# A change to a kernel

A Trainium2 kernel in raw Bass. Each change is traced through the code before it is run; then its result is given, and at the end why.

## The inputs

From the reference program:

~~~python
kernel_name = 'mk_conv_attn_hybrid_d4_conv_nchw128_5daa79'
~~~

The reference program's inputs, by name, type and shape:

~~~text
x: float32 [4, 128, 48, 48]
L0_conv_ln1_g: float32 [128]
L0_conv_ln1_b: float32 [128]
L0_conv_in_proj_w: float32 [512, 128]
L0_conv_conv_w: float32 [256, 1, 3, 3]
L0_conv_conv_b: float32 [256]
L0_conv_x_proj_w: float32 [4, 40, 256]
L0_conv_dt_w: float32 [4, 256, 8]
L0_conv_dt_b: float32 [4, 256]
L0_conv_A_logs: float32 [4, 256, 16]
L0_conv_Ds: float32 [4, 256]
L0_conv_outn_g: float32 [256]
L0_conv_outn_b: float32 [256]
L0_conv_out_proj_w: float32 [128, 256]
L1_conv_w_off: float32 [27, 128, 3, 3]
L1_conv_b_off: float32 [27]
L1_conv_weight: float32 [128, 128, 3, 3]
L1_conv_gamma: float32 [128]
L1_conv_beta: float32 [128]
L1_conv_run_mean: float32 [128]
L1_conv_run_var: float32 [128]
L2_attn_tok_W: float32 [128, 128]
L2_attn_tok_b: float32 [128]
L2_attn_ln1_g: float32 [8, 128]
L2_attn_ln1_b: float32 [8, 128]
L2_attn_Wq: float32 [8, 128, 128]
L2_attn_bq: float32 [8, 128]
L2_attn_Wk: float32 [8, 128, 128]
L2_attn_bk: float32 [8, 128]
L2_attn_Wv: float32 [8, 128, 128]
L2_attn_bv: float32 [8, 128]
L2_attn_Wo: float32 [8, 128, 128]
L2_attn_bo: float32 [8, 128]
L2_attn_ln2_g: float32 [8, 128]
L2_attn_ln2_b: float32 [8, 128]
L2_attn_W1: float32 [8, 128, 512]
L2_attn_b1: float32 [8, 512]
L2_attn_W2: float32 [8, 512, 128]
L2_attn_b2: float32 [8, 128]
L2_attn_proj: float32 [8, 44, 16]
L2_attn_enc_lin_W: float32 [128, 10]
L2_attn_enc_lin_b: float32 [10]
L2_attn_dec_lin_W: float32 [10, 128]
L2_attn_dec_lin_b: float32 [128]
L2_ffn_gate_w: float32 [64, 128]
L2_ffn_gate_b: float32 [64]
L2_ffn_weight1: float32 [64, 129, 512]
L2_ffn_weight2: float32 [64, 513, 128]
L3_attn_qkv_w: float32 [384, 128]
L3_attn_qkv_b: float32 [384]
L3_attn_out_w: float32 [128, 128]
L3_attn_out_b: float32 [128]
L3_ffn_gate_w: float32 [64, 128]
L3_ffn_gate_b: float32 [64]
L3_ffn_weight1: float32 [64, 129, 512]
L3_ffn_weight2: float32 [64, 513, 128]
~~~

## The kernel

This version passes the check below. Parts that the changes do not touch are left out, as marked.

~~~python
import numpy as np
import concourse.bass as bass
from concourse import mybir
from contextlib import ExitStack
F32 = mybir.dt.float32
BF16 = mybir.dt.bfloat16
I32 = mybir.dt.int32
U32 = mybir.dt.uint32
ALU = mybir.AluOpType
ACT = mybir.ActivationFunctionType
AX = mybir.AxisListType
B, C, HH, WW = 4, 128, 48, 48
L = HH * WW
T = B * L
CH = 384
class Op:
    def __init__(self, q):
        self.q, self.used, self.value, self.sem = q, False, 0, None
class Dma:
    def __init__(self, sem, value):
        self.sem, self.value, self.used = sem, value, True
class Queue:
    def __init__(self, core, name):
        self.core, self.name, self.items, self.last = core, name, [], None
    def wait(self, *producers):
# ... lines 26 to 33 left out
    def __call__(self, fn, *producers):
        self.wait(*producers)
# ... lines 36 to 41 left out
    def dma(self, sem, out, in_, *producers, **kw):
        self.wait(*producers)
        sem.count += 16
        d = Dma(sem.handle, sem.count)
        self.items.append((lambda e: e.dma_start(out, in_, **kw), d))
        return d
    def gather(self, sem, out, table, idx, *producers):
        self.wait(*producers)
# ... lines 50 to 75 left out
class DmaSem:
    def __init__(self, handle):
        self.handle, self.count = handle, 0
class Core:
    def __init__(self, nc, name, shared):
        self.nc, self.name, self.shared = nc, name, shared
        self.ctx = ExitStack()
        self.pe, self.v, self.s, self.g, self.sy = (Queue(self, n) for n in ("pe", "v", "s", "g", "sy"))
        self.queues = [self.pe, self.v, self.s, self.g, self.sy]
        self.dmas = []
    def sb(self, name, shape, dt=F32):
        return self.ctx.enter_context(self.nc.sbuf_tensor(f"{self.name}_{name}", shape, dt))
    def ps(self, name, shape, dt=F32):
        return self.ctx.enter_context(self.nc.psum_tensor(f"{self.name}_{name}", shape, dt))
    def dsem(self, name):
        d = DmaSem(self.shared.enter_context(self.nc.semaphore(f"{self.name}_{name}")))
        self.dmas.append(d)
        return d
    def finish(self):
# ... lines 95 to 99 left out
        for q in self.queues:
            q.count()
            s = self.shared.enter_context(self.nc.semaphore(f"{self.name}_{q.name}"))
            sems.append(s)
# ... lines 104 to 107 left out
        PLAYED.append(list(zip(self.queues, sems)))
# ... lines 109 to 118 left out
def mm(pe, out, lhsT, rhs, start, stop, *producers):
    return pe(lambda e: e.matmul(out, lhsT, rhs, start=start, stop=stop, skip_group_check=True), *producers)
def layer0(nc, sems, A, X, K):
    k = Core(nc, "a", sems)
    pe, v, s, g, sy = k.pe, k.v, k.s, k.g, k.sy
    CS = 768
    N = 16
    load = k.dsem("load")
    lx = k.dsem("lx")
# ... lines 128 to 153 left out
    t1 = k.sb("t1", [128, CH])
    t2 = k.sb("t2", [128, 2, CH])
# ... lines 156 to 160 left out
    pM = k.ps("pM", [128, 1, 512])
    for b in range(B):
        sy.dma(lx, X[:, b * L:(b + 1) * L], A["x"][b])
    cl = None
    for dst, src in ((w_in[:, :], A["a_in"]), (w_x[:, :, :, :], A["a_x"]), (w_dt[:, :, :], A["a_dt"]),
                     (col[:, :], A["a_col"]), (w_o[:, :, :], A["a_o"]), (al[:, :, :, :], A["a_al"]),
                     (sel0[:, :], A["sel0"])):
        cl = s.dma(load, dst, src)
# ... lines 169 to 175 left out
            cd.append(v(lambda e, h=h, t=t: e.tensor_scalar(cdiag[:, h, t, :], K["ident"], convw[:, h, t:t + 1],
                                                            None, ALU.mult), cl))
# ... lines 178 to 265 left out
    def back(b):
        bb = b % 2
        for c in range(6):
            cc = slice(c * CH, (c + 1) * CH)
# ... lines 270 to 297 left out
            xs = X[:, b * L + c * CH:b * L + (c + 1) * CH]
# ... lines 299 to 308 left out
    def proj(u):
# ... lines 310 to 313 left out
        for q in range(2):
# ... lines 315 to 334 left out
            r2 = v(lambda e, qs=qs: e.tensor_tensor(sp[64:96, 3, :], sp[64:96, 3, :], stk[64:96, ub, qs],
# ... lines 336 to 391 left out
    def unit(ui, u):
# ... lines 393 to 421 left out
        for n in range(N):
# ... lines 423 to 444 left out
            for h in range(2):
# ... lines 446 to 449 left out
                sc = v(scan, ea_[h], dbs[h])
# ... lines 451 to 492 left out
def layer1(nc, sems, A, X, K):
    k = Core(nc, "b", sems)
    pe, v, s, g, sy = k.pe, k.v, k.s, k.g, k.sy
    NT = L // 128
    ident = K["ident"]
    tab = [nc.dram_tensor(f"b_tab{b}", (49 * 49, 512), F32, kind="Internal").ap() for b in range(B)]
    tv = [t.rearrange("(y x) (q c) -> y x q c", y=49, q=4) for t in tab]
    load = k.dsem("load")
# ... lines 501 to 522 left out
    for dst, src in ((w_off[:, :, :], A["b_off"]), (w_c[:, :, :], A["b_w"]), (col[:, :], A["b_col"]),
                     (boff[:, :], A["b_boff"]), (base[:, :, :], A["b_base"])):
        cl = s.dma(load, dst, src)
    z = v(lambda e: e.memset(zero[:, :], 0.0))
    xp0 = v(lambda e: e.memset(xpad[:, :, :], 0.0))
    tb = k.dsem("tab")
# ... lines 529 to 539 left out
    bnr = v(lambda e: e.tensor_tensor(bn[:, 2:3], col[:, 1:2], bn[:, 1:2], ALU.subtract), q2)
    st = {"T": [None, None], "TT": None, "xpad": xp0, "F": None, "off": None, "wt": None,
          "idx": [None, None], "wq": [None, None], "Q": None}
    tsem = [k.dsem(f"t{b}") for b in range(B)]
    def prepare(b):
# ... lines 545 to 556 left out
        for dy in range(2):
            for dx in range(2):
                d = sy.dma(tsem[b], tv[b][1 - dy:49 - dy, 1 - dx:49 - dx, 2 * dy + dx, :].rearrange("y x c -> x y c"),
                           TT[:, :, :], ev)
        st["TT"] = d
        xr = s(lambda e: e.activation(xpad[:, 1:49, 1:49], X[:, b * L:(b + 1) * L].rearrange("p (a b) -> p a b", b=48),
                                      ACT.Copy), st["xpad"])
        for c in range(6):
            for t in range(9):
                dy, dx = t // 3, t % 3
                m = mm(pe, pF[0:27, 0:CH].rearrange("p (a b) -> p a b", b=48), w_off[:, t, :],
                       xpad[:, 8 * c + dy:8 * c + dy + 8, dx:dx + 48], t == 0, t == 8, xr, cl, st["F"])
            o = s(lambda e, c=c: e.activation(off[:, c * CH:(c + 1) * CH], pF[0:27, 0:CH], ACT.Identity,
                                              bias=boff[:, :]), m, st["off"])
            st["F"] = o
        st["xpad"] = m
        for j in range(NT):
            m = pe(lambda e, j=j: e.transpose(pQ[:, j * 27:(j + 1) * 27], off[:, j * 128:(j + 1) * 128],
                                              ident[0:27, 0:27]), o, st["Q"])
# ... lines 576 to 580 left out
        for a in range(2):
            last = v(lambda e, a=a: e.tensor_tensor(j9(w[a]), j9(base[:, a, :]), pq[:, :, 9 * a:9 * a + 9], ALU.add),
                     m, cl, last)
        e_ = s(lambda e: e.activation(j9(w[9]), pq[:, :, 18:27], ACT.Exp, scale=-1.0), last)
        st["Q"] = e_
        last = v(lambda e: e.tensor_scalar(w[9], w[9], 1.0, None, ALU.add), e_)
        last = v(lambda e: e.reciprocal(w[9], w[9]), last)
# ... lines 588 to 613 left out
        last = v(lambda e: e.tensor_scalar(w[4], w[2], 49.0, 50.0, ALU.mult, ALU.add), last)
        ir = v(lambda e: e.tensor_tensor(idx[:, bb, :], w[4], w[3], ALU.add), last, st["idx"][bb])
        st["wt"] = ir
        return wr, ir, [d, bz]
    gs = [k.dsem(f"g{i}") for i in range(3)]
# ... lines 619 to 626 left out
    for b in range(B):
        wr, ir, td = nxt
        bb = b % 2
        for j in range(NT):
            gi, di = n % 3, n % 2
            for t in range(9):
                gd = g.gather(gs[gi], gath[:, gi, t, :], tab[b], idx[:, bb, j * 9 + t:j * 9 + t + 1], ir, td, gfree[gi])
            dg = v(lambda e, di=di, bb=bb, j=j: e.tensor_tensor(
                diag[:, di, :, :], ident.unsqueeze(1).broadcast_to([128, 36, 128]),
                wq[:, bb, j * 9:(j + 1) * 9, :].rearrange("p t q -> p (t q)").unsqueeze(2).broadcast_to([128, 36, 128]),
                ALU.mult), wr, dfree[di])
            evs = []
            for t in range(9):
                pi = ng % 3
                for q_ in range(4):
                    m = mm(pe, pS[:, pi, (t % 4) * 128:(t % 4 + 1) * 128], gath[:, gi, t, q_ * 128:(q_ + 1) * 128],
                           diag[:, di, t * 4 + q_, :], q_ == 0, q_ == 3, gd, dg, pfree[pi])
                if t in (3, 7, 8):
                    t0, nt = 4 * (t // 4), t % 4 + 1
                    eng = s
                    evs.append(s(lambda e, pi=pi, di=di, t0=t0, nt=nt: e.activation(
                        S[:, di, t0:t0 + nt, :], pS[:, pi, 0:nt * 128].rearrange("p (t c) -> p t c", c=128),
                        ACT.Copy), m, sfree[di]))
                    pfree[pi] = evs[-1]
                    ng += 1
            gfree[gi] = dfree[di] = m
            for t in range(9):
                m = mm(pe, pO[:, 0:128], w_c[:, t, :], S[:, di, t, :], t == 0, t == 8, evs, ofree)
            sfree[di] = m
            c0 = b * L + j * 128
            ofree = s(lambda e, c0=c0: e.activation(X[:, c0:c0 + 128], pO[:, 0:128], ACT.Relu, scale=bn[:, 0:1],
                                                    bias=bn[:, 2:3]), m, bnr, st["xpad"])
            n += 1
            if j == 5 and b + 1 < B:
                nxt = prepare(b + 1)
        st["idx"][bb] = gd
        st["wq"][bb] = dg
    k.finish()
def run_tasks(tasks, threads):
    tasks = list(tasks)
    live = [None] * len(threads)
    while tasks or any(live):
        for n, th in enumerate(threads):
            if live[n] is None and tasks:
                live[n] = tasks.pop(0)(th)
            if live[n] is not None:
                try:
                    next(live[n])
# ... lines 675 to 683 stand in the diff
    pe, v, s = k.pe, k.v, k.s
    pa, pb = th.pa[:, 0:CH], th.pb[:, 0:CH]
    m = mm(pe, pa, K["j128"], x, True, True, *producers)
    yield
    c = v(lambda e: e.tensor_tensor(cen, x, pa, ALU.subtract), m)
    q = s(lambda e: e.activation(sq, cen, ACT.Square), c)
    yield
    m = mm(pe, pb, K["j128"], sq, True, True, q)
    r = s(lambda e: e.activation(sq, pb, ACT.Ln, bias=K["eps5"]), m)
    r = s(lambda e: e.activation(sq, sq, ACT.Exp, scale=-0.5), r)
    yield
    r = v(lambda e: e.tensor_tensor(cen, cen, sq, ALU.mult), r)
    if affine:
        r = v(lambda e: e.tensor_scalar(out, cen, affine[0], affine[1], ALU.mult, ALU.add), r)
    th.op = r
def layer2a(nc, sems, A, X, K):
    k = Core(nc, "c", sems)
    pe, v, s, g, sy = k.pe, k.v, k.s, k.g, k.sy
    NH, M, EPS, RATIO = 8, 44, 1e-4, 44 ** -0.5
    NF = NH * M
    FC = ((0, 128), (128, 256), (256, 352))
    ident = K["ident"]
    scr = nc.dram_tensor("c_scr", (B, 128, L), F32, kind="Internal").ap()
    cl_s = k.dsem("cl")
    wl_s = [k.dsem("w0"), k.dsem("w1")]
    sc_s = k.dsem("scr")
# ... lines 710 to 736 stand in the diff
        cl = s.dma(cl_s, dst, src)
    for b in range(B):
        sc = sy.dma(sc_s, scr[b], X[:, b * L:(b + 1) * L])
    on = v(lambda e: e.memset(ones[:, :], 1.0))
    on = v(lambda e: e.memset(V[:, :, 128:129], 1.0))
# ... lines 742 to 749 stand in the diff
        return W[:, i % 2, a:a + n]
    def wcol(i, n):
        return W[:, i % 2, 1536 + NF + n:1536 + NF + n + 1]
# ... lines 753 to 794 stand in the diff
                cs = g(lambda e: e.tensor_tensor(t0, t0, sincos[:, 1, c * CH:(c + 1) * CH], ALU.mult), a, m)
                r = v(lambda e: e.tensor_tensor(t1, pa, sincos[:, 0, c * CH:(c + 1) * CH], ALU.mult), m)
                yield
                if w == 1:
                    r = v(lambda e: e.tensor_tensor(t0, t0, t1, ALU.add), r, cs)
# ... lines 800 to 807 stand in the diff
                        p = (th.pa, th.pb)[t % 2][:, 0:NF]
                        ph = p.rearrange("p (h m) -> p h m", h=NH)
                        kt = 3 * c + t
                        m = mm(pe, p, t0[:, t * 128:(t + 1) * 128], wsl(i, 1536, NF), True, True, r, last)
                        f = v(lambda e, ph=ph, kt=kt: e.tensor_reduce(MX[:, kt, :], ph, AX.X, ALU.max), m, kfree[0])
                        last = v(lambda e, ph=ph, kt=kt, t=t: e.tensor_tensor(
                            KF[:, kt, :].rearrange("p (h m) -> p h m", h=NH), ph,
                            sm[:, t, 1, :].unsqueeze(2).broadcast_to([128, NH, M]), ALU.subtract), m, dg, kfree[0])
                        yield
                    kd = last
                    th.op = last
                else:
                    q = v(lambda e: e.tensor_tensor(qd, t0, t1, ALU.add), r, cs, qfree[n % 2])
            akd[n, c] = [vv, kd, q, f]
            th.done = q
        return task
# ... lines 824 to 834 stand in the diff
            m = mm(pe, pM[:, 0:8], ones[:, :], mxs[:, 0:8], True, True, r)
            yield
            mb = v(lambda e: e.tensor_copy(mxb[:, :], pM[:, 0:8]), m)
            for c in range(6):
                kf = KF[:, 3 * c:3 * c + 3, :]
                kh = kf.rearrange("p t (h m) -> p t h m", h=NH)
                r = v(lambda e, kh=kh: e.tensor_tensor(
                    kh, kh, mxb[:, :].unsqueeze(1).unsqueeze(3).broadcast_to([128, 3, NH, M]), ALU.subtract), mb)
                r = s(lambda e, kf=kf: e.activation(kf, kf, ACT.Exp), r)
                r = g(lambda e, kf=kf: e.tensor_scalar(kf, kf, EPS, RATIO, ALU.add, ALU.mult), r)
                yield
# ... lines 846 to 887 stand in the diff
                m = mm(pe, pp[:, 0:NF], q[:, t * 128:(t + 1) * 128], wsl(i, 1536, NF), True, True, fs[t % 2], dg)
                r = v(lambda e, ph=ph, t=t: e.tensor_reduce(sm[:, t, 0, :], ph, AX.X, ALU.max), m)
                r = v(lambda e, t=t: e.tensor_tensor(sm[:, t, 0, :], sm[:, t, 0, :], sm[:, t, 1, :], ALU.add), r)
# ... lines 891 to 903 stand in the diff
                pp = (th.pa, th.pb)[f % 2]
                for t in range(3):
                    m = pe(lambda e, pp=pp, z=z, t=t, a0=a0, a1=a1: e.transpose(
                        pp[0:z, t * 128:(t + 1) * 128], QF[:, t, a0:a1], ident), e_, fs[f % 2])
                if f == 1:
# ... lines 909 to 933 stand in the diff
    def task_c(n, c):
        i, b = n // B, n % B
# ... lines 936 to 944 stand in the diff
                pp = (th.pa, th.pb)[j % 2]
# ... lines 946 to 955 stand in the diff
            r = v(lambda e: e.scalar_tensor_tensor(out=x, in0=th.pa[:, 0:CH], scalar=wcol(i, 7), in1=x, op0=ALU.add,
                                                   op1=ALU.add), m)
# ... lines 958 to 970 stand in the diff
    load_w(1)
# ... lines 972 to 999 stand in the diff
    k.finish()
def experts(nc, sems, A, X, K, name):
    k = Core(nc, name, sems)
    pe, v, s, g, sy = k.pe, k.v, k.s, k.g, k.sy
    E, GE, NB = 64, 4, 3
    ident = K["ident"]
    w1d, w2d = A[f"{name}_w1"], A[f"{name}_w2"]
    load = k.dsem("load")
    wsem = [k.dsem(f"w{n}") for n in range(NB)]
    gw = k.sb("gw", [128, E + 1])
    b1r = k.sb("b1r", [E, 512])
    b2r = k.sb("b2r", [E, 128])
    bT = k.sb("bT", [128, 5, E])
    XT = k.sb("XT", [128, 72, 128])
    LG = k.sb("LG", [128, 2, L])
    R = k.sb("R", [128, L])
    P = k.sb("P", [128, 2, L])
    PT = k.sb("PT", [128, 2, 18, 128])
    W1 = k.sb("W1", [128, NB, GE, 512])
    W2 = k.sb("W2", [128, NB, GE, 4, 128])
    pool = k.sb("pool", [128, E, 4])
    H = k.sb("H", [128, 2, GE * 16])
    O = k.sb("O", [128, 4, E])
    OE = k.sb("OE", [128, 2, 128])
    st = k.sb("st", [128, 2, 11])
    threads = [Thread(k, n, (CH, CH)) for n in range(3)]
    pX = k.ps("pX", [128, 512])
    pY = k.ps("pY", [128, 512])
    for dst, src in ((gw[:, :], A[f"{name}_g"]), (b1r[:, :], w1d[:, 128, :]), (b2r[:, :], w2d[:, 512, :])):
        cl = s.dma(load, dst, src)
    s.tables("natural_log_exp_and_others")
    wfree = [None] * NB
    wd = {}
    def fetch(n):
        i = n % NB
        for e0 in range(GE):
            ex = n * GE + e0
            sy.dma(wsem[i], W1[:, i, e0, :], w1d[ex, 0:128, :], wfree[i])
            wd[n] = sy.dma(wsem[i], W2[:, i, e0, :, :].rearrange("p j o -> p (j o)"),
                           w2d[ex, 0:512, :].rearrange("(p j) o -> p (j o)", j=4))
    for n in range(NB):
        fetch(n)
    for j in range(4):
        m = pe(lambda e, j=j: e.transpose(pX[:, j * E:(j + 1) * E], b1r[:, j:512:4], ident[0:E, 0:E]), cl)
    m = pe(lambda e: e.transpose(pX[:, 4 * E:5 * E], b2r[:, :], ident[0:E, 0:E]), cl)
# ... lines 1045 to 1047 left out
    def norm(b, c):
        def task(th):
            b2, pr = b % 2, b // 2
            x = X[:, b * L + c * CH:b * L + (c + 1) * CH]
            t0, t1 = th.t[0][:, :], th.t[1][:, :]
            yield from ln_chunk(k, K, th, x, t0, t1, th.done)
            r = th.op
            p = th.pa[64 * b2:64 * b2 + 64, 0:CH]
            m = mm(pe, p, gw[:, 0:E], t0, True, True, r, cl)
            r2 = s(lambda e: e.activation(LG[64 * b2:64 * b2 + 64, pr, c * CH:(c + 1) * CH], p, ACT.Identity,
                                          bias=gw[64 * b2:64 * b2 + 64, E:E + 1]), m)
            yield
            for t in range(3):
                m = pe(lambda e, t=t: e.transpose(th.pb[:, t * 128:(t + 1) * 128], t0[:, t * 128:(t + 1) * 128],
                                                  ident), r)
            r = v(lambda e: e.tensor_copy(XT[:, b * 18 + 3 * c:b * 18 + 3 * c + 3, :],
                                          th.pb[:, 0:CH].rearrange("p (t n) -> p t n", t=3)), m, r2)
            th.done = r
            ends[pr] += [r2, r]
# ... lines 1067 to 1069 left out
    def choose(pr):
        def task(th):
            while len(ends[pr]) < 24:
                yield
            lg = LG[:, pr, :]
            mx, nm, sm = st[:, pr, 0:8], st[:, pr, 8:9], st[:, pr, 9:10]
            r = v(lambda e: e.max(mx, lg), ends[pr])
            r2 = v(lambda e: e.tensor_scalar(nm, st[:, pr, 0:1], -1.0, None, ALU.mult), r)
            ex = s(lambda e: e.activation(P[:, pr, :], lg, ACT.Exp, bias=nm, accum_out=sm), r2)
# ... lines 1079 to 1081 left out
            r2 = v(lambda e: e.reciprocal(st[:, pr, 10:11], sm), ex)
            r = v(lambda e: e.scalar_tensor_tensor(out=P[:, pr, :], in0=R[:, :], scalar=st[:, pr, 10:11],
                                                   in1=P[:, pr, :], op0=ALU.mult, op1=ALU.mult), r, r2)
# ... lines 1085 to 1087 left out
            fs = [th.done, th.done]
            outs = []
            for q in range(0, 18, 4):
                z = min(4, 18 - q)
                pp = (th.pa, th.pb)[q // 4 % 2]
                for t in range(z):
                    m = pe(lambda e, pp=pp, t=t, q=q: e.transpose(
                        pp[:, t * 128:(t + 1) * 128], P[:, pr, (q + t) * 128:(q + t + 1) * 128], ident),
                        pr_, fs[q // 4 % 2])
                r = s(lambda e, pp=pp, q=q, z=z: e.activation(
                    PT[:, pr, q:q + z, :], pp[:, 0:z * 128].rearrange("p (t n) -> p t n", n=128), ACT.Copy), m)
                fs[q // 4 % 2] = r
                outs.append(r)
                yield
            for b2 in range(2):
                b = 2 * pr + b2
                for t in range(18):
                    m = mm(pe, th.pa[:, b2 * E:(b2 + 1) * E], XT[:, b * 18 + t, :], PT[:, pr, t, b2 * E:(b2 + 1) * E],
# ... lines 1106 to 1112 left out
    run_tasks([norm(b, c) for b in (0, 1) for c in range(6)] + [choose(0)] +
              [norm(b, c) for b in (2, 3) for c in range(6)] + [choose(1)], threads)
# ... lines 1115 to 1159 left out
    banks = [threads[1].pb, threads[2].pa, threads[2].pb]
# ... lines 1161 to 1171 left out
def experts2(nc, sems, A, X, K):
    experts(nc, sems, A, X, K, "d")
def experts3(nc, sems, A, X, K):
    experts(nc, sems, A, X, K, "f")
def attention(nc, sems, A, X, K):
    k = Core(nc, "e", sems)
    pe, v, s, g, sy = k.pe, k.v, k.s, k.g, k.sy
    SCALE = float(1.0 / np.sqrt(32))
    NT = L // 128
    ident = K["ident"]
    load = k.dsem("load")
# ... lines 1183 to 1185 left out
    QK = k.sb("QK", [128, B, 2, L])
    V = k.sb("V", [128, B, NT, 128])
    P = k.sb("P", [128, 2, L])
    T = k.sb("T", [128, 3, 512])
    qh = k.sb("qh", [128, 2, 4, 128])
    sm = k.sb("sm", [128, 2, 4, 3])
# ... lines 1192 to 1194 left out
    for dst, src in ((w[:, :], A["e_w"]), (bvr[:, :], A["e_bv"]), (cm[:, :], A["e_cm"])):
        cl = s.dma(load, dst, src)
# ... lines 1197 to 1199 left out
    outer, k.ctx = k.ctx, pctx
    threads = [Thread(k, n, (CH, CH)) for n in range(3)]
    k.ctx = outer
    def qkv(b, c):
        def task(th):
            cs = slice(c * CH, (c + 1) * CH)
            x = X[:, b * L + c * CH:b * L + (c + 1) * CH]
            t0, t1 = th.t[0][:, :], th.t[1][:, :]
# ... lines 1208 to 1212 left out
            r2 = v(lambda e: e.tensor_scalar(QK[:, b, 1, cs], th.pb[:, 0:CH], w[:, 513:514], None, ALU.add), m)
# ... lines 1214 to 1221 left out
    run_tasks([qkv(b, c) for b in range(B) for c in range(6)], threads)
# ... lines 1223 to 1235 left out
    qfree = [None, None]
# ... lines 1237 to 1248 left out
        for j, (a0, a1) in enumerate(cuts):
# ... lines 1250 to 1254 left out
        qfree[d] = m
# ... lines 1256 to 1270 left out
    def back(it, exs, todo):
# ... lines 1272 to 1281 left out
        for t0 in range(0, i + 1, 4):
            t1 = min(t0 + 4, i + 1)
# ... lines 1284 to 1304 left out
        if h == 3:
# ... lines 1306 to 1309 left out
            for hh in range(4):
                r2 = v(lambda e, d=d, hh=hh: e.tensor_scalar(
                    On[:, d, 32 * hh:32 * hh + 32], pO[:, hh * 128 + 32 * hh:hh * 128 + 32 * hh + 32],
                    sm[:, d, hh, 2:3], None, ALU.mult), m, r, onf[d])
            smf[d] = r2
            ofree = r2
            tail.append((d, b, i, r2))
    tail = []
    def project():
# ... lines 1319 to 1322 left out
        m = onf[d] = pe(lambda e: e.transpose(pT[:, pi, 0:128], On[:, d, :], ident), r, ptf[pi])
        r = ptf[pi] = v(lambda e: e.tensor_copy(OT[:, d, :], pT[:, pi, 0:128]), m, otf[d])
        turned.append((d, b, i, r))
    turned = []
    def project2():
# ... lines 1328 to 1332 left out
        x = X[:, b * L + i * 128:b * L + (i + 1) * 128]
        ptf[pi] = v(lambda e: e.scalar_tensor_tensor(out=x, in0=pT[:, pi, 128:256], scalar=w[:, 514:515], in1=x,
                                                     op0=ALU.add, op1=ALU.add), m)
    otf = [None, None]
    onf = [None, None]
    items = [(b, i, h) for b in range(B) for i in range(NT) for h in range(4)]
    for n, it in enumerate(items):
        it = (n, *it)
# ... lines 1341 to 1357 left out
def program(nc, A, out):
    with ExitStack() as sems:
        Xt = sems.enter_context(nc.sbuf_tensor("X", [128, T], F32))
        cst = sems.enter_context(nc.sbuf_tensor("cst", [128, 4, 128], F32))
        X = Xt[:, :]
        K = {"ident": cst[:, 0, :], "j128": cst[:, 1, :], "j256": cst[:, 2, :],
             "eps5": cst[:, 3, 0:1], "one": cst[:, 3, 1:2]}
        k = Core(nc, "init", sems)
        ld = k.dsem("ld")
        k.sy.dma(ld, cst[:, 0, :], A["ident"])
# ... lines 1368 to 1372 left out
        for phase in PHASES:
            phase(nc, sems, A, X, K)
        k = Core(nc, "fin", sems)
        st = k.dsem("st")
        for b in range(B):
            k.sy.dma(st, out[b], X[:, b * L:(b + 1) * L])
        k.finish()
        play_all(nc)
def layout(i):
    f = np.float32
    asc = np.ascontiguousarray
    a = {}
    a["x"] = asc(i["x"].reshape(B, C, L))
    a["ident"] = np.eye(128, dtype=f)
    a["a_in"] = asc(i["L0_conv_in_proj_w"].T)
    xp = i["L0_conv_x_proj_w"]
    xp = np.concatenate([xp[:, 0:8], xp[:, 8:40], xp[:, 8:40], xp[:, 8:40]], axis=1)
    a["a_x"] = asc(xp.transpose(2, 0, 1).reshape(2, 128, 4, 104).transpose(1, 0, 2, 3))
    a["a_dt"] = asc(i["L0_conv_dt_w"].transpose(2, 0, 1))
    g = [i["L0_conv_conv_b"][:, None], i["L0_conv_conv_w"].reshape(256, 9), i["L0_conv_dt_b"].T, i["L0_conv_Ds"].T,
         i["L0_conv_outn_g"][:, None], i["L0_conv_outn_b"][:, None]]
    g = np.concatenate(g, axis=1).reshape(2, 128, 20).transpose(1, 0, 2).reshape(128, 40)
    a["a_col"] = asc(np.concatenate([i["L0_conv_ln1_g"][:, None], i["L0_conv_ln1_b"][:, None], g], axis=1))
    a["a_o"] = asc(i["L0_conv_out_proj_w"].T.reshape(2, 128, 128).transpose(1, 0, 2))
    a["a_al"] = asc(i["L0_conv_A_logs"].reshape(4, 2, 128, 16).transpose(2, 0, 1, 3))
    a["sel0"] = (np.arange(96)[:, None] % 32 == np.arange(32)[None]).astype(f)
    off = i["L1_conv_w_off"].reshape(27, 128, 9)
    order = list(range(0, 18, 2)) + list(range(1, 18, 2)) + list(range(18, 27))
    a["b_off"] = asc(off[order].transpose(1, 2, 0))
    a["b_boff"] = asc(i["L1_conv_b_off"][order][:, None])
    a["b_w"] = asc(i["L1_conv_weight"].reshape(128, 128, 9).transpose(1, 2, 0))
    a["b_col"] = asc(np.stack([i[f"L1_conv_{n}"] for n in ("gamma", "beta", "run_mean", "run_var")], axis=1))
    pos = np.arange(L).reshape(18, 128).T[:, :, None]
    tap = np.arange(9)[None, None]
    a["b_base"] = np.stack([pos // 48 + tap // 3 - 1, pos % 48 + tap % 3 - 1], axis=1).reshape(128, 2, 162).astype(f)
    P = "L2_attn_"
    pos = np.arange(L, dtype=f)
    def emb(dim):
        inv = (f(1.0) / np.power(f(10000.0), np.arange(0, dim, 2, dtype=f) / f(dim))).astype(f)
        ang = pos[:, None] * inv[None, :]
        return np.concatenate([np.sin(ang), np.cos(ang)], axis=-1).astype(f)
    a["c_pe"] = asc(emb(128).T)
    lpe = emb(16)
    a["c_sc"] = asc(np.stack([np.tile(np.repeat(lpe[:, :8], 2, axis=-1), (1, 8)).T,
                              np.tile(np.repeat(lpe[:, 8:], 2, axis=-1), (1, 8)).T], axis=1))
    r = np.zeros((128, 128), f)
    ev = np.arange(0, 128, 2)
    r[ev + 1, ev] = -1
# ... lines 1421 to 1427 stand in the diff
    a["c_misc"] = asc(np.concatenate([i[P + "tok_W"], i[P + "enc_lin_W"], i[P + "tok_b"][:, None], eb], axis=1))
    a["c_dec"] = asc(np.concatenate([i[P + "dec_lin_W"], np.zeros((10, 1), f)], axis=1))
    a["c_decb"] = asc(i[P + "dec_lin_b"][:, None])
    pb = np.zeros((8, 128, 8, 44), f)
    pt = i[P + "proj"].transpose(0, 2, 1)
    for h in range(8):
        pb[:, 16 * h:16 * h + 16, h, :] = pt
    cols = [i[P + n][:, :, None] for n in ("ln1_g", "ln1_b", "bq", "bk", "bo", "ln2_g", "ln2_b", "b2")]
# ... lines 1436 to 1443 stand in the diff
        a[n + "_w1"] = i[p + "weight1"]
        a[n + "_w2"] = i[p + "weight2"]
    qb = i["L3_attn_qkv_b"]
    a["e_w"] = asc(np.concatenate([i["L3_attn_qkv_w"].T, i["L3_attn_out_w"].T, qb[:128, None], qb[128:256, None],
                                   i["L3_attn_out_b"][:, None], np.zeros((128, 1), f)], axis=1))
    a["e_bv"] = asc(np.concatenate([qb[256:], np.ones(128, f)])[None])
    a["e_cm"] = np.where(np.arange(128)[None] <= np.arange(128)[:, None], f(0), f(-1e30)).astype(f)
    return a
def kernel(**inputs):
    import concourse.bacc as _bacc
    from concourse import mybir as _mybir
    from concourse.bass_utils import run_bass_kernel_spmd as _run
    inputs = {n: np.asarray(v) for n, v in inputs.items()}
    arrays = {f"in_{n}": v for n, v in layout(inputs).items()}
    nc = _bacc.Bacc("TRN2", target_bir_lowering=False, num_devices=1)
    A = {n[3:]: nc.dram_tensor(n, v.shape, _mybir.dt.from_np(v.dtype), kind="ExternalInput").ap()
         for n, v in arrays.items()}
    out = nc.dram_tensor("out_0", (B, C, L), F32, kind="ExternalOutput").ap()
    program(nc, A, out)
    r = _run(nc, [arrays], core_ids=[0])
    return r.results[0]["out_0"].reshape(B, C, HH, WW)
~~~

## The check

Each version is built for the chip and then run in the instruction-level simulator with its race detector on. The run must end, and the outputs must be finite and agree with the reference within bounds. A version can fail by a data race, a semaphore race, a deadlock, NaN or inf, wrong values, a read of memory that it has not written, or a refusal by the build. The simulator fills memory that was never written with NaN and refuses most reads of bytes that still belong to an earlier tile.

## Change 1, to the kernel above

~~~diff
--- before.py
+++ after.py
@@ -675,9 +675,9 @@
                 except StopIteration:
                     live[n] = None
 class Thread:
-    def __init__(self, k, n, sizes):
+    def __init__(self, k, n, sizes, banks=2):
         self.pa = k.ps(f"pa{n}", [128, 512])
-        self.pb = k.ps(f"pb{n}", [128, 512])
+        self.pb = k.ps(f"pb{n}", [128, 512]) if banks == 2 else self.pa
         self.t = [k.sb(f"th{n}_{j}", [128, z]) for j, z in enumerate(sizes)]
         self.done = None
 def ln_chunk(k, K, th, x, cen, sq, *producers, affine=None, out=None):
@@ -710,27 +710,27 @@
     pe_s = [k.dsem(f"pe{i}") for i in range(3)]
     sincos = k.sb("sincos", [128, 2, L])
     rot = k.sb("rot", [128, 128])
-    maskc = k.sb("maskc", [128, 3, 128])
+    maskc = k.sb("maskc", [128, 3, 136])
     d8 = k.sb("d8", [128, 8])
     ones = k.sb("ones", [8, 128])
     misc = k.sb("misc", [128, 128 + 10 + 1 + 1])
     dec = k.sb("dec", [10, 128 + 1])
-    W = k.sb("W", [128, 2, 4 * 128 + 512 + 512 + NF + 12])
-    bv = k.sb("bv", [1, 2, 128])
+    W = k.sb("W", [128, 2, 4 * 128 + 512 + 512 + NF + 12 + 128])
     KF = k.sb("KF", [128, 18, NF])
     V = k.sb("V", [128, 18, 129])
     Q = k.sb("Q", [128, 2, L])
-    U = k.sb("U", [128, 1, L])
-    ctx = k.sb("ctx", [128, 2, 2, 3, 128])
+    U = k.sb("U", [128, 2, L])
+    ctx = k.sb("ctx", [128, 2, 3, 136])
     MX = k.sb("MX", [128, 18, 8])
     mx2 = k.sb("mx2", [128, 8])
     mxb = k.sb("mxb", [128, 8])
     mxs = k.sb("mxs", [8, 9])
     ks = k.sb("ks", [128, 3])
-    threads = [Thread(k, n, (CH, CH, CH, 3 * NF, 3 * CH)) for n in range(3)]
+    threads = [Thread(k, n, (3 * CH, 3 * NF), banks=1) for n in range(6)]
+    for th in threads:
+        th.t = [th.t[0][:, j * CH:(j + 1) * CH] for j in range(3)] + [th.t[1][:, :], th.t[0]]
     small = {id(th): k.sb(f"sm{n}", [128, 3, 2, 8]) for n, th in enumerate(threads)}
     pC = k.ps("pC", [128, 512])
-    pM = k.ps("pM", [128, 512])
     decb = k.sb("decb", [128, 1])
     for dst, src in ((decb[:, :], A["c_decb"]), (sincos[:, :, :], A["c_sc"]), (rot[:, :], A["c_rot"]), (maskc[:, :, :], A["c_mask"]),
                      (d8[:, :], A["c_d8"]), (misc[:, :], A["c_misc"]), (dec[:, :], A["c_dec"])):
@@ -742,8 +742,7 @@
     ctxz = v(lambda e: e.memset(ks[:, :], 0.0))
     wl = [None, None]
     def load_w(i, *producers):
-        sy.dma(wl_s[i % 2], bv[:, i % 2, :], A["c_bv"][i:i + 1], *producers)
-        d = sy.dma(wl_s[i % 2], W[:, i % 2, :], A["c_W"][i])
+        d = sy.dma(wl_s[i % 2], W[:, i % 2, :], A["c_W"][i], *producers)
         p = W[:, i % 2, 1536:1536 + NF]
         wl[i % 2] = g(lambda e: e.tensor_scalar(p, p, 0.5, None, ALU.mult), d)
     def wsl(i, a, n):
@@ -753,42 +752,44 @@
     xr = [[None] * 6 for _ in range(B)]
     akd = {}
     mdone, bdone = {}, {}
-    kfree, qfree, ufree, cfree = [None], [None, None], [None], [None, None]
+    kfree, qfree, ufree, cfree, pcfree = [None], [None, None], [None, None], [None, None], [None]
     def xs(b, c):
         return X[:, b * L + c * CH:b * L + (c + 1) * CH]
     def tok(b, c):
         def task(th):
-            yield from ln_chunk(k, K, th, xs(b, c), th.t[0][:, :], th.t[1][:, :], cl, th.done)
-            m = mm(pe, th.pa[:, 0:CH], misc[:, 0:128], th.t[0][:, :], True, True, th.op)
+            yield from ln_chunk(k, K, th, xs(b, c), th.t[0], th.t[1], cl, th.done)
+            m = mm(pe, th.pa[:, 0:CH], misc[:, 0:128], th.t[0], True, True, th.op)
             n = c % 3
-            pd = sy.dma(pe_s[n], th.t[2][:, :], A["c_pe"][:, c * CH:(c + 1) * CH], th.done, pdone[n])
+            pd = sy.dma(pe_s[n], th.t[2], A["c_pe"][:, c * CH:(c + 1) * CH], th.done, pdone[n])
             yield
             x = xs(b, c)
             r = v(lambda e: e.scalar_tensor_tensor(out=x, in0=th.pa[:, 0:CH], scalar=misc[:, 138:139],
-                                                   in1=th.t[2][:, :], op0=ALU.add, op1=ALU.add), m, pd, sc)
+                                                   in1=th.t[2], op0=ALU.add, op1=ALU.add), m, pd, sc)
             th.done = xr[b][c] = pdone[n] = r
         return task
     pdone = [None] * 3
     def task_a(n, c):
         i, b = n // B, n % B
         def task(th):
-            t0, t1, t2 = (th.t[j][:, :] for j in range(3))
+            t0, t1, t2 = th.t[0:3]
             sm = small[id(th)]
             yield from ln_chunk(k, K, th, xs(b, c), t0, t1, xr[b][c], th.done, wl[i % 2],
                                 affine=(wcol(i, 0), wcol(i, 1)), out=t2)
             u = th.op
             pa, pb = th.pa[:, 0:CH], th.pb[:, 0:CH]
             for t in range(3):
-                mm(pe, th.pa[:, t * 128:(t + 1) * 128], t2[:, t * 128:(t + 1) * 128], wsl(i, 256, 128),
-                   True, False, u)
-                m = mm(pe, th.pa[:, t * 128:(t + 1) * 128], ones[0:1, :], bv[:, i % 2, :], False, True, on)
-            vv = s(lambda e: e.activation(V[:, 3 * c:3 * c + 3, 0:128],
-                                          th.pa[:, 0:CH].rearrange("p (t n) -> p t n", t=3), ACT.Copy),
-                   m, kfree[0])
+                m = mm(pe, th.pa[:, t * 128:(t + 1) * 128], t2[:, t * 128:(t + 1) * 128], wsl(i, 256, 128),
+                       True, True, u)
+            while n and n - 1 not in mdone:
+                yield
+            vv = v(lambda e: e.tensor_tensor(V[:, 3 * c:3 * c + 3, 0:128],
+                                             th.pa[:, 0:CH].rearrange("p (t n) -> p t n", t=3),
+                                             wsl(i, 1536 + NF + 12, 128).unsqueeze(1).broadcast_to([128, 3, 128]),
+                                             ALU.add), m, kfree[0])
             yield
             for w, dst, bias in ((1, 0, 3), (0, 1, 2)):
                 qd = Q[:, n % 2, c * CH:(c + 1) * CH]
-                m = mm(pe, pb, wsl(i, w * 128, 128), t2, True, True, u, th.op)
+                m = mm(pe, pb, wsl(i, w * 128, 128), t2, True, True, u, th.op, vv)
                 a = s(lambda e, bias=bias: e.activation(t0, pb, ACT.Identity, bias=wcol(i, bias)), m)
                 yield
                 m = mm(pe, pa, rot[:, :], t0, True, True, a, vv)
@@ -800,8 +801,8 @@
                     sq = g(lambda e: e.tensor_tensor(t1, t0, t0, ALU.mult), r)
                     yield
                     for t in range(3):
-                        m = mm(pe, pb[:, 8 * t:8 * t + 8], t1[:, t * 128:(t + 1) * 128], d8[:, :], True, True, sq)
-                    dg = v(lambda e: e.tensor_copy(sm[:, :, 1, :], pb[:, 0:24].rearrange("p (t h) -> p t h", h=8)), m)
+                        m = mm(pe, th.pb[:, CH + 8 * t:CH + 8 * t + 8], t1[:, t * 128:(t + 1) * 128], d8[:, :], True, True, sq)
+                    dg = v(lambda e: e.tensor_copy(sm[:, :, 1, :], th.pb[:, CH:CH + 24].rearrange("p (t h) -> p t h", h=8)), m)
                     yield
                     last = dg
                     for t in range(3):
@@ -824,11 +825,12 @@
     def task_m(n):
         i, b = n // B, n % B
         def task(th):
+            pM = th.pa
             while any((n, c) not in akd for c in range(6)):
                 yield
             deps = [akd[n, c] for c in range(6)]
             r = v(lambda e: e.tensor_reduce(mx2[:, :], MX[:, :, :].rearrange("p t h -> p h t"), AX.X, ALU.max), deps)
-            m = pe(lambda e: e.transpose(pM[0:8, 0:128], mx2[:, :], ident), r, cfree[0], cfree[1])
+            m = pe(lambda e: e.transpose(pM[0:8, 0:128], mx2[:, :], ident), r, th.done)
             yield
             r = v(lambda e: e.tensor_reduce(mxs[:, 8:9], pM[0:8, 0:128], AX.X, ALU.max), m)
             r = v(lambda e: e.tensor_scalar(mxs[:, 0:8], ident[0:8, 0:8], mxs[:, 8:9], None, ALU.mult), r)
@@ -846,42 +848,40 @@
                 for t in range(3 * c, 3 * c + 3):
                     for f, (a0, a1) in enumerate(FC):
                         m = mm(pe, pC[0:a1 - a0, f * 129:(f + 1) * 129], KF[:, t, a0:a1], V[:, t, :],
-                               t == 0 and f == 0, t == 17, r, on)
+                               t == 0 and f == 0, t == 17, r, on, pcfree[0])
                 yield
             kfree[0] = m
-            cc = ctx[:, n % 2, :, :, :]
-            r = v(lambda e: e.tensor_tensor(cc[0:96, 0, 2, :], pC[0:96, 258:386], maskc[0:96, 2, :], ALU.mult),
-                  m, cl, cfree[n % 2], ctxz)
-            for f in range(2):
-                r = v(lambda e, f=f: e.tensor_tensor(cc[:, 0, f, :], pC[:, f * 129:f * 129 + 128], maskc[:, f, :],
-                                                     ALU.mult), m, cl)
-            r2 = v(lambda e: e.tensor_copy(ks[:, 0:2], pC[:, 0:258].rearrange("p (f n) -> p f n", n=129)[:, :, 128]), m)
-            r2 = v(lambda e: e.tensor_copy(ks[0:96, 2:3], pC[0:96, 386:387]), r2)
-            yield
-            for f, (a0, a1) in enumerate(FC):
-                z = a1 - a0
-                r = v(lambda e, f=f, z=z: e.tensor_scalar(cc[0:z, 1, f, :], maskc[0:z, f, :], ks[0:z, f:f + 1], None,
-                                                          ALU.mult), r2, r)
-            cfree[0] = cfree[1] = None
-            mdone[n] = r
+            cc = ctx[:, n % 2, :, :]
+            p3 = pC[:, 0:387].rearrange("p (f n) -> p f n", n=129)
+            r2 = v(lambda e: e.tensor_copy(ks[:, 0:2], p3[:, 0:2, 128]), m, ctxz)
+            r2 = v(lambda e: e.tensor_copy(ks[0:96, 2:3], p3[0:96, 2:3, 128]), r2)
+            r = v(lambda e: e.tensor_tensor(cc[:, 0:2, 0:128], p3[:, 0:2, 0:128], maskc[:, 0:2, 0:128], ALU.mult),
+                  m, cl, cfree[n % 2])
+            r = v(lambda e: e.tensor_tensor(cc[0:96, 2, 0:128], p3[0:96, 2, 0:128], maskc[0:96, 2, 0:128], ALU.mult),
+                  m, cl, cfree[n % 2])
+            r = v(lambda e: e.tensor_tensor(cc[:, :, 128:136], maskc[:, :, 128:136],
+                                            ks[:, :].unsqueeze(2).broadcast_to([128, 3, 8]), ALU.mult), r2, r)
+            pcfree[0] = [r, r2]
+            th.done = mdone[n] = r
         return task
     def task_b(n, c):
         i, b = n // B, n % B
         def task(th):
             while n not in mdone:
                 yield
-            t0, t1 = th.t[0][:, :], th.t[1][:, :]
+            t0, t1 = th.t[0], th.t[1]
             QF = th.t[3][:, :].rearrange("p (t f) -> p t f", t=3)
             QT = th.t[4][:, :].rearrange("p (f t) -> p f t", f=3)
             sm = small[id(th)]
             pa, pb = th.pa[:, 0:CH], th.pb[:, 0:CH]
             q = Q[:, n % 2, c * CH:(c + 1) * CH]
             sq = g(lambda e: e.tensor_tensor(t1, q, q, ALU.mult), akd[n, c], th.done)
+            ta, tb = th.t[3][:, 0:CH], th.t[3][:, CH:2 * CH]
             for t in range(3):
-                m = mm(pe, pb[:, 8 * t:8 * t + 8], t1[:, t * 128:(t + 1) * 128], d8[:, :], True, True, sq)
-            dg = v(lambda e: e.tensor_copy(sm[:, :, 1, :], pb[:, 0:24].rearrange("p (t h) -> p t h", h=8)), m)
-            yield
-            fs = [None, dg]
+                m = mm(pe, th.pb[:, CH + 8 * t:CH + 8 * t + 8], t1[:, t * 128:(t + 1) * 128], d8[:, :], True, True, sq)
+            dg = v(lambda e: e.tensor_copy(sm[:, :, 1, :], th.pb[:, CH:CH + 24].rearrange("p (t h) -> p t h", h=8)), m)
+            yield
+            fs = [dg, dg]
             for t in range(3):
                 pp = (th.pa, th.pb)[t % 2]
                 ph = pp[:, 0:NF].rearrange("p (h m) -> p h m", h=NH)
@@ -891,13 +891,12 @@
                 r = v(lambda e, ph=ph, t=t: e.tensor_tensor(
                     QF[:, t, :].rearrange("p (h m) -> p h m", h=NH), ph,
                     sm[:, t, 0, :].unsqueeze(2).broadcast_to([128, NH, M]), ALU.subtract), r)
-                fs[t % 2] = r
+                fs[0] = fs[1] = r
                 yield
             qfree[n % 2] = m
             e_ = s(lambda e: e.activation(QF, QF, ACT.Exp), r)
             e_ = g(lambda e: e.tensor_scalar(QF, QF, EPS, RATIO, ALU.add, ALU.mult), e_)
             yield
-            fs = [fs[0], fs[1]]
             qt = []
             for f, (a0, a1) in enumerate(FC):
                 z = a1 - a0
@@ -909,25 +908,33 @@
                     r = v(lambda e, pp=pp, f=f, z=z: e.tensor_copy(QT[0:z, f, :], pp[0:z, 0:CH]), m)
                 else:
                     r = s(lambda e, pp=pp, f=f, z=z: e.activation(QT[0:z, f, :], pp[0:z, 0:CH], ACT.Copy), m)
-                fs[f % 2] = r
+                fs[0] = fs[1] = r
                 qt.append(r)
                 yield
-            for w, pp in ((1, th.pb), (0, th.pa)):
+            po = th.pa[:, 0:408].rearrange("p (t n) -> p t n", n=136)
+            for t in range(3):
                 for f, (a0, a1) in enumerate(FC):
                     z = a1 - a0
-                    m = mm(pe, pp[:, 0:CH], ctx[0:z, n % 2, w, f, :], QT[0:z, f, :], f == 0, f == 2, qt, mdone[n], fs)
-                if w == 1:
-                    rc = s(lambda e: e.activation(t0, pb, ACT.Ln), m)
-                    rc = s(lambda e: e.activation(t0, t0, ACT.Exp, scale=-1.0), rc)
-            r = v(lambda e: e.tensor_tensor(t0, pa, t0, ALU.mult), m, rc)
-            yield
-            m = mm(pe, pb, wsl(i, 384, 128), t0, True, True, r, rc)
+                    m = mm(pe, po[:, t, :], QT[0:z, f, t * 128:(t + 1) * 128], ctx[0:z, n % 2, f, :],
+                           t == 0 and f == 0, f == 2, qt, mdone[n])
+            cfree[n % 2] = m
+            r = v(lambda e: e.reciprocal(sm[:, :, 0, :], po[:, :, 128:136]), m)
+            r = v(lambda e: e.tensor_tensor(ta.rearrange("p (t h d) -> p t h d", t=3, h=NH),
+                                            po[:, :, 0:128].rearrange("p t (h d) -> p t h d", h=NH),
+                                            sm[:, :, 0, :].unsqueeze(3).broadcast_to([128, 3, NH, 16]), ALU.mult), r)
+            yield
+            for t in range(3):
+                m = pe(lambda e, t=t: e.transpose(th.pa[:, t * 128:(t + 1) * 128], ta[:, t * 128:(t + 1) * 128],
+                                                  ident), r)
+            r = s(lambda e: e.activation(tb, pa, ACT.Copy), m)
+            yield
+            m = mm(pe, pb, wsl(i, 384, 128), tb, True, True, r)
             x = xs(b, c)
             r = v(lambda e: e.scalar_tensor_tensor(out=x, in0=pb, scalar=wcol(i, 4), in1=x, op0=ALU.add,
                                                    op1=ALU.add), m)
             yield
-            yield from ln_chunk(k, K, th, x, t0, t1, r, affine=(wcol(i, 5), wcol(i, 6)),
-                                out=U[:, 0, c * CH:(c + 1) * CH])
+            yield from ln_chunk(k, K, th, x, ta, tb, r, ufree[n % 2], affine=(wcol(i, 5), wcol(i, 6)),
+                                out=U[:, n % 2, c * CH:(c + 1) * CH])
             bdone[n, c] = th.op
             th.done = th.op
         return task
@@ -936,9 +943,8 @@
         def task(th):
             while any((n, cc) not in bdone for cc in range(6)):
                 yield
-            G = th.t[3][:, :], th.t[4][:, :]
-            gt = [G[0][:, 0:CH], G[0][:, CH:2 * CH], G[1][:, 0:CH], G[1][:, CH:2 * CH]]
-            u = U[:, 0, c * CH:(c + 1) * CH]
+            gt = [th.t[3][:, 0:CH], th.t[3][:, CH:2 * CH], th.t[0], th.t[1]]
+            u = U[:, n % 2, c * CH:(c + 1) * CH]
             fs = [th.done, th.done]
             gs = []
             for j in range(4):
@@ -946,10 +952,9 @@
                 m = mm(pe, pp[:, 0:CH], wsl(i, 512 + j * 128, 128), u, True, True, bdone[n, c], fs[j % 2], th.done)
                 r = s(lambda e, pp=pp, j=j: e.activation(gt[j], pp[:, 0:CH], ACT.Gelu, bias=wcol(i, 8 + j)),
                       m, [bdone[n, cc] for cc in range(6)])
-                fs[j % 2] = r
+                fs[0] = fs[1] = r
                 gs.append(r)
-                if j % 2:
-                    yield
+                yield
             for j in range(4):
                 m = mm(pe, th.pa[:, 0:CH], wsl(i, 1024 + j * 128, 128), gt[j], j == 0, j == 3, gs[j], fs[0])
             x = xs(b, c)
@@ -958,13 +963,13 @@
             yield
             if i == 3:
                 m = mm(pe, th.pb[0:10, 0:CH], misc[:, 128:138], x, True, True, r, fs[1])
-                r = s(lambda e: e.activation(th.t[0][0:10, :], th.pb[0:10, 0:CH], ACT.Gelu, bias=misc[0:10, 139:140]),
+                r = s(lambda e: e.activation(th.t[2][0:10, :], th.pb[0:10, 0:CH], ACT.Gelu, bias=misc[0:10, 139:140]),
                       m)
-                m = mm(pe, th.pa[:, 0:CH], dec[:, 0:128], th.t[0][0:10, :], True, True, r)
+                m = mm(pe, th.pa[:, 0:CH], dec[:, 0:128], th.t[2][0:10, :], True, True, r)
                 yield
                 r = s(lambda e: e.activation(x, th.pa[:, 0:CH], ACT.Identity, bias=decb[:, :]), m, r)
             xr[b][c] = th.done = r
-            ufree[0] = r
+            ufree[n % 2] = r
         return task
     s.tables("natural_log_exp_and_others")
     load_w(0)
@@ -972,28 +977,29 @@
     run_tasks([tok(b, c) for b in range(B) for c in range(6)], threads)
     STEPS = 8 * B
     run_tasks([task_a(0, c) for c in range(6)] + [task_m(0)], threads)
-    for n in range(STEPS):
-        i = n // B
-        if n % B == 0 and 1 <= i and i + 1 < 8:
+    for n0 in range(0, STEPS, 2):
+        i = n0 // B
+        if n0 % B == 0 and 1 <= i and i + 1 < 8:
             load_w(i + 1, pe.last, v.last, s.last, g.last)
         ts = []
-        for c in range(6):
-            ts.append(task_b(n, c))
+        for n in (n0, n0 + 1):
+            for c in range(6):
+                ts.append(task_b(n, c))
+                if n + 1 < STEPS:
+                    ts.append(task_a(n + 1, c))
             if n + 1 < STEPS:
-                ts.append(task_a(n + 1, c))
-        if n + 1 < STEPS:
-            ts.append(task_m(n + 1))
+                ts.append(task_m(n + 1))
         run_tasks(ts, threads)
-        run_tasks([task_c(n, c) for c in range(6)], threads)
+        run_tasks([task_c(n, c) for n in (n0, n0 + 1) for c in range(6)], threads)
         s.tables("natural_log_exp_and_others")
     def fin(b, c):
         def task(th):
             nn = c % 3
-            d = sy.dma(pe_s[nn], th.t[0][:, :], scr[b][:, c * CH:(c + 1) * CH], th.done, pdone[nn], sc)
+            d = sy.dma(pe_s[nn], th.t[0], scr[b][:, c * CH:(c + 1) * CH], th.done, pdone[nn], sc)
             x = xs(b, c)
             r = s(lambda e: e.activation(x, x, ACT.Tanh), xr[b][c])
             yield
-            r = v(lambda e: e.tensor_tensor(x, x, th.t[0][:, :], ALU.add), r, d)
+            r = v(lambda e: e.tensor_tensor(x, x, th.t[0], ALU.add), r, d)
             th.done = pdone[nn] = r
         return task
     run_tasks([fin(b, c) for b in range(B) for c in range(6)], threads)
@@ -1421,7 +1427,8 @@
     r[ev, ev + 1] = 1
     a["c_rot"] = r
     feat = np.arange(384).reshape(3, 128).T
-    a["c_mask"] = (feat[:, :, None] // 44 == np.arange(128)[None, None] // 16).astype(f)
+    head = np.concatenate([np.arange(128) // 16, np.arange(8)])
+    a["c_mask"] = (feat[:, :, None] // 44 == head[None, None]).astype(f)
     a["c_d8"] = ((np.arange(128)[:, None] // 16 == np.arange(8)[None]) * 0.125).astype(f)
     eb = np.zeros((128, 1), f)
     eb[:10, 0] = i[P + "enc_lin_b"]
@@ -1436,8 +1443,8 @@
     cols.append(i[P + "b1"].reshape(8, 4, 128).transpose(0, 2, 1))
     a["c_W"] = asc(np.concatenate([i[P + "Wq"], i[P + "Wk"], i[P + "Wv"], i[P + "Wo"], i[P + "W1"],
                                    i[P + "W2"].reshape(8, 4, 128, 128).transpose(0, 2, 1, 3).reshape(8, 128, 512),
-                                   pb.reshape(8, 128, 352)] + cols, axis=2))
-    a["c_bv"] = asc(i[P + "bv"])
+                                   pb.reshape(8, 128, 352)] + cols +
+                                  [np.broadcast_to(i[P + "bv"][:, None, :], (8, 128, 128))], axis=2))
     for n, p in (("d", "L2_ffn_"), ("f", "L3_ffn_")):
         gb = i[p + "gate_b"]
         a[n + "_g"] = asc(np.concatenate([i[p + "gate_w"].T, np.concatenate([gb, gb])[:, None]], axis=1))
~~~

### Trace

1. The diff, hunk by hunk.
- `Thread` gains `banks`; with 1, `self.pb` is `self.pa`.
- Layer2a buffers: `maskc` has 136 columns, `bv` is folded into `W` (+128), `U` gets two slots, and `ctx` is [128,2,3,136]. There are six one-bank threads whose `th.t[4]` aliases `th.t[0..2]`, and `pM` goes.
- `load_w`: one DMA instead of two.
- `tok`: the same code on slices; `pe_s[n]` and `pdone[n]` keep `n = c % 3`.
- `task_a`: V bias added on `v`, a wait for `mdone[n-1]`, and head sums at bank columns 384 to 408.
- `task_m`: `pM = th.pa`, new `ctx` build, `pcfree`.
- `task_b`: output is token-major, then normalised, transposed and projected.
- `task_c`: `U[:, n % 2]`, and `gt` in t3/t0/t1.
- Main loop: steps in pairs. `fin`: slices only. `layout`: `c_mask` and `c_W`.

2. Space. PSUM: six thread banks plus `pC` make 7 of 8.
SBUF bytes per partition: X 36864, cst 2048, sincos 18432, W 2·2028·4 = 16224, KF 25344, V 9288, Q 18432, U 18432, ctx 3264, maskc 1632, threads 6·2208·4 = 52992, rot 512, ones 512, misc 560, dec 516, MX 576, small 1152, and about 148 for the rest. The total is 206928. Usable is about 208 KiB, so it fits.

3. Layout. `c_W` columns: 4·128 + 512 + 512 = 1536, plus 352, 12 and 128 = 2028, equal to `W`. The bias at `1536 + NF + 12` is the broadcast `bv`. `head` has 136 entries; features 352 and up give 8, which matches none. These agree.

4. One bank per thread: does a PE write land over an unread value? In `ln_chunk` the `pb` matmul waits on `q`, which waits on `c`, the reader of `pa`. In `task_a` the K matmul now also waits on `vv`. The rot matmul waits on `a`, and the head sums wait on `sq`, which follows the vector read. The feature matmuls wait on `last`, issued after `f` on the FIFO vector queue. In `task_b`, `fs[0] = fs[1] = r` chains each read to the next write. Every reuse is ordered.

5. Aliases. `QT` covers t0..t2, and `t1` holds q² until the `d8` matmuls; the first QT write follows `e_`, which follows those. `ta`/`tb` cover QF; `ta` is written after `m`, whose `qt` includes all transposes. In `task_c`, `gt[2]`, `gt[3]` are t0, t1 and the gelu goes through `m`, which waits on `th.done`. That is covered.

6. Accumulation. `po` uses `t == 0 and f == 0` as the only start. It spans 128 partitions and clears the bank's bits, so t = 1 and 2 overwrite first and then add. Width is 3·136 = 408 ≤ 512. The Trainium skill's PSUM page permits one first flag with disjoint columns. `pC` follows the same form and waits on `pcfree[0]`. `ks` rows 96..127 of column 2 are zero from the memset, and `ctx` is read only to row 96 for f = 2. All defined.

7. Paired steps: can threads all spin? For n0 = 0 the list is b(0,c), a(1,c), m(1), b(1,c), a(2,c), m(2). Everything m(1) needs precedes it, and the waiters on `mdone[1]` come after m(1). At n0 = 30, m(31) precedes b(31,c). No generator deadlock. KF and MX writes of a(2) come after `mdone[1]`, hence read the right `kfree`. b(0,5) reaches `qfree` after 4 yields and `cfree` after 8, while a(1,5) has more than that before m(1) can proceed. W slot reloads at n0 = 4i wait on all four `.last`. Sound.

8. Six threads against three semaphores. The lines in `tok`:
`n = c % 3`
`pd = sy.dma(pe_s[n], th.t[2], ..., th.done, pdone[n])`
`th.done = xr[b][c] = pdone[n] = r`
With three threads, only c, c+1, c+2 were live in step. Does six still leave one DMA per semaphore?
First trip: tok(0,0)..tok(0,5) are live. Each yields three times in `ln_chunk`. In the fourth round tok(0,0) issues its DMA on `pe_s[0]` (count 16, `pdone[0]` None, `th.done` None) and yields. tok(0,1) and tok(0,2) take `pe_s[1]` and `pe_s[2]`. Then, in the same round, tok(0,3) has n = 0: `pdone[0]` is still None, since it is assigned only after the yield. Its DMA goes on `pe_s[0]`, count 32, with no wait.
In the fifth round tok(0,0)'s `scalar_tensor_tensor` waits on `pd`, `pe_s[0] >= 16`.

9. Does anything else order the second DMA behind that wait? Both are on `sy`, and their printed producers are None. Issue order is no completion order: the Trainium skill's DMA page says two DMAs in flight on one semaphore let the first one's wait pass on the second one's engine completions. Sixteen can be reached with part of tok(0,0)'s positional data absent. The same holds for tok(0,4) on `pe_s[1]` and tok(0,5) on `pe_s[2]`.

10. Middle trip: tok(1,0) reads `pdone[0]` as whatever tok(0,3) left, and tok(1,3) in the same round reads that same value, so the pair again overlaps. `fin` repeats this with `nn = c % 3` and `d = sy.dma(pe_s[nn], ...)` before its yield. The helper lines 26 to 33 are left out; they can only emit waits for the producers passed, and here there are none.

11. Other semaphores: `load`, `cl` and `sc` waits take the last count of a batch, so the full sum is needed. `wl_s` alternates, and a reload waits on engines that consumed the earlier one. Nothing further.

12. Weighing. Banks, aliases, space, layout and the pairing hold. The fault met first is in the `tok` phase: a wait for 16 on `pe_s[0]` with two unordered increments of 16 outstanding, present on every schedule as a missing order. A stale read of `th.t[2]` would be its consequence, so a data-race report is the nearest alternative. The forecast is a semaphore race.

Verdict before the run: it fails with a semaphore race (chance of passing: 6 in 100).

### Result

The version failed with a semaphore race.

~~~text
SemaphoreRace: DVE (I-59369) waits for semaphore $131 c_pe0 >= 16, which can be met by SP (I-104215) (incremented it to 16) and also by SP (I-104218) (incremented it to 32): on hardware the wait may pass after either.
~~~

## Trying a fix

Step 8 found it: `$131 c_pe0` is `pe_s[0]`, DVE's wait for 16 is tok(0,0)'s, and SP's 16 and 32 are the DMAs of tok(0,0) and tok(0,3). Six live chunks need six semaphores and `pdone` entries, indexed by `c`, in `fin` too.

~~~diff
--- before.py
+++ after.py
@@ -708,5 +708,5 @@
     wl_s = [k.dsem("w0"), k.dsem("w1")]
     sc_s = k.dsem("scr")
-    pe_s = [k.dsem(f"pe{i}") for i in range(3)]
+    pe_s = [k.dsem(f"pe{i}") for i in range(6)]
     sincos = k.sb("sincos", [128, 2, L])
     rot = k.sb("rot", [128, 128])
@@ -760,5 +760,5 @@
             yield from ln_chunk(k, K, th, xs(b, c), th.t[0], th.t[1], cl, th.done)
             m = mm(pe, th.pa[:, 0:CH], misc[:, 0:128], th.t[0], True, True, th.op)
-            n = c % 3
+            n = c
             pd = sy.dma(pe_s[n], th.t[2], A["c_pe"][:, c * CH:(c + 1) * CH], th.done, pdone[n])
             yield
@@ -768,5 +768,5 @@
             th.done = xr[b][c] = pdone[n] = r
         return task
-    pdone = [None] * 3
+    pdone = [None] * 6
     def task_a(n, c):
         i, b = n // B, n % B
@@ -995,5 +995,5 @@
     def fin(b, c):
         def task(th):
-            nn = c % 3
+            nn = c
             d = sy.dma(pe_s[nn], th.t[0], scr[b][:, c * CH:(c + 1) * CH], th.done, pdone[nn], sc)
             x = xs(b, c)
~~~

Each `c` now owns a semaphore, and its next DMA follows `pdone[c]`, the vector operation that waited for the previous one. The six threads advance together, so that entry is set before its next use, in `fin` too. Three more semaphores are added, and SBUF is unchanged. The remaining risk is a fault in the one-bank threads or paired steps that the first stop hid; their orders appear closed. Chance of passing: 87 in 100.

The patched version passed the check.

The run confirms that six semaphores and six `pdone` entries clear the report, and no further fault showed; the patched version was not run on a chip. The patch cures the fault, gives up no overlap and keeps the change whole. Indexing by `c` suits six chunks on six threads. The `fin` lines were not tested alone. How many semaphores the kernel holds was not counted; the build accepted it.

## Why change 1 failed

The deciding rule is in the Trainium skill's DMA page: two DMAs in flight sharing one semaphore let the wait pass before the first has landed, seen on trn2 as stale partitions. The later increments were ordered neither after the wait nor after the increments it counted. Before the change, three threads kept one live chunk per semaphore, and `pdone` was assigned before the next use. A chip could read a partly loaded `th.t[2]`, so harm is real.

The trace in hindsight. The forecast was right, and steps 8 and 9 decided it. The byte total of step 2, recounted, is 206928 with the stated "about 148 for the rest" (`d8` 32, `mx2` 32, `mxb` 32, `mxs` 36, `ks` 12, `decb` 4). The patched version keeps the buffers, banks and paired steps, which bears out steps 2 to 7 as far as the check reaches. Step 9 rested in part on the left-out body of `wait`, which step 10 said. Step 10's "here there are none" holds only for the first trip: in the middle trip and in `fin` producers are passed, but none of them orders one DMA of a pair after the wait for the other. The `fin` overlap of step 10 follows from the code; the failing run stopped in the `tok` phase and did not report it separately.

To carry over. When a change raises the number of tasks in flight, check every semaphore and guard picked by a modulus of the old number, above all where the guard is assigned only after a yield that follows the DMA.
